# Starting the counted-group work earlier at a lower rate, and reordering the side work inside each group's sums

A Trainium2 kernel in Tile, reviewed for correctness before it was run.

## The reference

~~~python
import numpy as np
import jax
import jax.numpy as jnp
def _softmax(x, axis=-1):
    return jax.nn.softmax(x, axis=axis)
def _gelu(x):
    return jax.nn.gelu(x, approximate=True)
def _silu(x):
    return jax.nn.silu(x)
def _sigmoid(x):
    return jax.nn.sigmoid(x)
def _layernorm(x, axis=-1, eps=1e-05):
    m = jnp.mean(x, axis=axis, keepdims=True)
    v = jnp.var(x, axis=axis, keepdims=True)
    return (x - m) / jnp.sqrt(v + eps)
def _scatter_add(tgt, idx, src, axis=0):
    return tgt.at[idx].add(src)
def _segment_sum(src, seg, n):
    return jax.ops.segment_sum(src, seg, n)
kernel_name = 'mk_gnn_preln_d1_gnn_r8_3d1fe4'
def setup_inputs(seed: int=0):
    np.random.seed(seed)
    _w = jnp.asarray
    def _rec_inputs():
        import jax
        import jax.numpy as jnp
        _gk = jax.random.key(seed)
        x = -0.0002117 + 1 * jax.random.normal(jax.random.fold_in(_gk, 1), (12500, 256), jnp.float32)
        src = jax.random.randint(jax.random.fold_in(_gk, 2), (200000,), 0, 12500, jnp.int32)
        dst = jax.random.randint(jax.random.fold_in(_gk, 3), (200000,), 0, 12500, jnp.int32)
        _o = jnp.argsort(dst, stable=True)
        src = src[_o]
        dst = dst[_o]
        return (x, src, dst)
    x, src, dst = _rec_inputs()
    def _L0_gnn_setup():
        import jax, jax.numpy as jnp
        import numpy as np
        N = 12500
        D = 256
        E = 37500
        BN_EPS = 1e-05
        def _batchnorm(x, gamma, beta):
            mean = jnp.mean(x, axis=0)
            var = jnp.var(x, axis=0)
            return (x - mean) * jax.lax.rsqrt(var + BN_EPS) * gamma + beta
        key = jax.random.key(seed)
        ks = jax.random.split(key, 8)
        h = jax.random.normal(ks[0], (N, D), dtype=jnp.float32)
        edge_index = jax.random.randint(ks[1], (2, E), 0, N, dtype=jnp.int64)
        W1 = jax.random.normal(ks[2], (D, 2 * D), dtype=jnp.float32) / np.sqrt(D)
        b1 = jnp.zeros((2 * D,), dtype=jnp.float32)
        g1 = jnp.ones((2 * D,), dtype=jnp.float32)
        bt1 = jnp.zeros((2 * D,), dtype=jnp.float32)
        W2 = jax.random.normal(ks[3], (2 * D, D), dtype=jnp.float32) / np.sqrt(2 * D)
        b2 = jnp.zeros((D,), dtype=jnp.float32)
        g2 = jnp.ones((D,), dtype=jnp.float32)
        bt2 = jnp.zeros((D,), dtype=jnp.float32)
        eps_gin = jnp.zeros((), dtype=jnp.float32)
        return {'h': h, 'edge_index': edge_index, 'W1': W1, 'b1': b1, 'g1': g1, 'bt1': bt1, 'W2': W2, 'b2': b2, 'g2': g2, 'bt2': bt2, 'eps_gin': eps_gin}
    _L0_gnn_all = _L0_gnn_setup()
    _L0_gnn_in = {k: v for k, v in _L0_gnn_all.items() if k in ('W1', 'b1', 'g1', 'bt1', 'W2', 'b2', 'g2', 'bt2', 'eps_gin')}
    del _L0_gnn_all
    return {'x': x, 'src': src, 'dst': dst, 'L0_gnn_W1': _L0_gnn_in['W1'], 'L0_gnn_b1': _L0_gnn_in['b1'], 'L0_gnn_g1': _L0_gnn_in['g1'], 'L0_gnn_bt1': _L0_gnn_in['bt1'], 'L0_gnn_W2': _L0_gnn_in['W2'], 'L0_gnn_b2': _L0_gnn_in['b2'], 'L0_gnn_g2': _L0_gnn_in['g2'], 'L0_gnn_bt2': _L0_gnn_in['bt2'], 'L0_gnn_eps_gin': _L0_gnn_in['eps_gin']}
def reference(x, src, dst, L0_gnn_W1, L0_gnn_b1, L0_gnn_g1, L0_gnn_bt1, L0_gnn_W2, L0_gnn_b2, L0_gnn_g2, L0_gnn_bt2, L0_gnn_eps_gin):
    import jax
    import jax.numpy as jnp
    def _L0_gnn_ref(h, edge_index, W1, b1, g1, bt1, W2, b2, g2, bt2, eps_gin):
        import jax, jax.numpy as jnp
        import numpy as np
        N = 12500
        D = 256
        E = 37500
        BN_EPS = 1e-05
        def _batchnorm(x, gamma, beta):
            mean = jnp.mean(x, axis=0)
            var = jnp.var(x, axis=0)
            return (x - mean) * jax.lax.rsqrt(var + BN_EPS) * gamma + beta
        src, dst = (edge_index[0], edge_index[1])
        agg = jax.ops.segment_sum(h[src], dst, num_segments=N)
        z = (1.0 + eps_gin) * h + agg
        t = jnp.dot(z, W1) + b1
        t = jax.nn.relu(_batchnorm(t, g1, bt1))
        conv_out = jnp.dot(t, W2) + b2
        out = jax.nn.relu(_batchnorm(conv_out + h, g2, bt2))
        return out
    edge_index = jnp.stack([src, dst])
    h = jnp.maximum(_layernorm(x, axis=-1), 0.0)
    x = x + _L0_gnn_ref(h, edge_index, L0_gnn_W1, L0_gnn_b1, L0_gnn_g1, L0_gnn_bt1, L0_gnn_W2, L0_gnn_b2, L0_gnn_g2, L0_gnn_bt2, L0_gnn_eps_gin)
    return x
_drawn_inputs = setup_inputs
def setup_inputs(seed=0):
    import zlib
    import numpy as np
    out = dict(_drawn_inputs(seed))
    spreads = {'L0_gnn_b1': (0.0, 0.8),
     'L0_gnn_g1': (1.0, 0.2),
     'L0_gnn_bt1': (0.0, 0.302),
     'L0_gnn_b2': (0.0, 0.8),
     'L0_gnn_g2': (1.0, 0.2),
     'L0_gnn_bt2': (0.0, 0.1)}
    factors = {}
    for name, (base, spread) in spreads.items():
        noise = np.random.default_rng([zlib.crc32(name.encode()), seed]).standard_normal(out[name].shape)
        drawn = base * np.exp(spread * noise) if base else spread * noise
        out[name] = jnp.asarray(drawn.astype(out[name].dtype))
    for name, factor in factors.items():
        out[name] = (out[name] * factor).astype(out[name].dtype)
    return out
~~~

## The kernel before

This version passed the check below.

Parts that the change does not touch are left out, as marked.

~~~python
import functools
from contextlib import ExitStack
import concourse.bass as bass
import concourse.tile as tile
from concourse import mybir
from concourse._compat import with_exitstack
F32 = mybir.dt.float32
F32R = mybir.dt.float32r
BF16 = mybir.dt.bfloat16
I32 = mybir.dt.int32
AF = mybir.ActivationFunctionType
OP = mybir.AluOpType
PSUM = bass.MemoryType.PSUM
DRAM = bass.MemoryType.DRAM
P = 128
R = 4
EPS = 1e-5
GT = 12
MARGIN = 64
AHEAD = 4
LEAD = 30
EARLY = 2
FRONT = 2
RING = 4
LOW = 8
XIN = 1
COUNTED = tuple(range(41, 131, 9))
WINDOWS = 4
BLOCKS = 8
BEGIN = 31
RATE = 1.6
COPIES = 2
GROUP = 4
GAHEAD = 3
CLOSE = 5
@with_exitstack
def kernel_body(
    ctx: ExitStack,
    tc: tile.TileContext,
    x: bass.AP,
    src: bass.AP,
    dst: bass.AP,
    w1: bass.AP,
    b1: bass.AP,
    g1: bass.AP,
    bt1: bass.AP,
    w2: bass.AP,
    b2: bass.AP,
    g2: bass.AP,
    bt2: bass.AP,
    eps_gin: bass.AP,
    out: bass.AP,
):
    nc = tc.nc
    N, D = x.shape
    E = src.shape[0]
    H = w1.shape[1]
    DC = D // P
    HC = H // P
    CH = P * R
    NCH = -(-N // CH)
    assert N % R == 0 and E // P >= LEAD * GT
    chunks = []
    for g in range(NCH):
        rows = min(CH, N - g * CH)
        chunks.append((g * CH, rows // R))
    NTILE = -(-E // P)
    full_tiles = E // P
    left = E - full_tiles * P
    NG = -(-NTILE // GT)
    assert max(LEAD, NCH) < NG - CLOSE
    STEP = -(-N * P * GT // E)
    WIDE = P + 2 * MARGIN
    NBLK = -(-max(NTILE, NG * GT) // P)
    PU = -(-max(NTILE, NG * GT) // NBLK)
    NC = len(COUNTED)
    WT, WD = GT // WINDOWS, P // WINDOWS
    NB = -(-N // P)
    NS = -(-NB // BLOCKS)
    c_first, c_every = COUNTED[0], COUNTED[1] - COUNTED[0]
    def counted_of(v):
        return v[:, c_first : COUNTED[-1] + 1 : c_every]
    def tiles_of(v):
        return counted_of(v[:, : NG * GT].rearrange("p (g t) -> p g t", t=GT))
    consts = ctx.enter_context(tc.tile_pool(name="consts", bufs=1))
    dram = ctx.enter_context(tc.tile_pool(name="dram", bufs=1, space=DRAM))
    h_one = dram.tile([N, D], F32, name="h_one")
    def move(eng, sb, table, g, store):
        n0, w = chunks[g]
        full = w - w % 16
        for p0, p1 in ((0, full), (full, w)):
            if p0 == p1:
                continue
            side = table[n0 + p0 * R : n0 + p1 * R, :].rearrange("(p c) d -> p c d", c=R)
            if store:
                eng.dma_start(side, sb[p0:p1])
            else:
                eng.dma_start(sb[p0:p1], side)
    jp = consts.tile([P, P], I32, name="jp")
    nc.gpsimd.iota(jp, pattern=[[1, P]], base=0, channel_multiplier=-1)
    ident = consts.tile([P, P], F32, name="ident")
    diagonal = nc.vector.tensor_scalar(ident, jp, 0.0, None, op0=OP.is_equal)
    ones = consts.tile([P, 1], F32, name="ones")
    nc.vector.memset(ones, 1.0)
    epst = consts.tile([P, 1], F32, name="epst")
    nc.vector.memset(epst, EPS)
    srcT = consts.tile([P, NBLK * P], I32, name="srcT")
    dstT = consts.tile([P, NBLK * P], F32, name="dstT")
    shift = consts.tile([P, NG], F32, name="shift")
    base = consts.tile([P, NG], F32, name="base")
    flag = consts.tile([1, 1], I32, name="flag")
    inner = consts.tile([P, NC, GT], F32, name="inner")
    col_i = consts.tile([P, WIDE], I32, name="col_i")
    row_i = consts.tile([P, 1], I32, name="row_i")
    srcE = consts.tile([P, EARLY * GT], I32, name="srcE")
    srcF = consts.tile([P, 1], I32, name="srcF")
    lands = [
        (consts.tile([P, LOW, D], F32, name=f"gta{k}"), consts.tile([P, GT - LOW, D], F32, name=f"gtb{k}"))
        for k in range(EARLY)
    ]
    early = [((0, LOW, a), (LOW, GT, b)) for a, b in lands]
    def slots(ga, t, n=1):
        for lo, hi, tile_ in ga:
            if lo <= t < hi:
                assert t + n <= hi
                return tile_[:, t - lo : t - lo + n, :]
    def slot(ga, t):
        return slots(ga, t)[:, 0, :]
    def relative(to, start):
        nc.vector.tensor_tensor(
            to[:, : NG * GT].rearrange("p (g t) -> p g t", t=GT),
            dstT[:, : NG * GT].rearrange("p (g t) -> p g t", t=GT),
            start.unsqueeze(2).to_broadcast([P, NG, GT]),
            op=OP.subtract,
        )
    gin = consts.tile([P, 1], F32, name="gin")
    gin1 = consts.tile([P, 1], F32, name="gin1")
    w1s = consts.tile([P, DC, H], F32, name="w1s")
    w2s = consts.tile([P, HC, D], F32, name="w2s")
    vec_list = [(b1, HC), (g1, HC), (bt1, HC), (b2, DC), (g2, DC), (bt2, DC)]
    VN = sum(n for _, n in vec_list)
    vrows = consts.tile([VN, P], F32, name="vrows")
    vcols = consts.tile([P, VN], F32, name="vcols")
    vec = []
    at = 0
    for _, n in vec_list:
        vec.append(vcols[:, at : at + n])
        at += n
    b1c, g1c, bt1c, b2c, g2c, bt2c = vec
    with ExitStack() as es:
        raw = es.enter_context(tc.tile_pool(name="raw", bufs=1))
        ps_t = es.enter_context(tc.tile_pool(name="ps_t", bufs=3, space=PSUM))
        ps_v = es.enter_context(tc.tile_pool(name="ps_v", bufs=1, space=PSUM))
        PART = NBLK * P
        whole = E // PART
        rest = E - whole * PART
        assert PU <= P and whole == PU - 1
        nc.scalar.dma_start(srcF, src[(GT - 1) * P : GT * P].rearrange("(p o) -> p o", o=1))
        ahead = raw.tile([EARLY * GT, P], I32, name="ahead")
        nc.sync.dma_start(ahead, src[: EARLY * GT * P].rearrange("(p e) -> p e", e=P))
        aheadf = raw.tile([EARLY * GT, P], F32, name="aheadf")
        with tc.issue_after(diagonal.ins):
            nc.vector.tensor_copy(aheadf, ahead)
        pe = ps_v.tile([P, EARLY * GT], F32, name="pe")
# ... lines 165 to 175 left out
        pv = ps_v.tile([P, VN], F32, name="pv")
        with tc.issue_after(turned.ins):
            nc.tensor.transpose(pv, vrows, ident[:VN, :VN])
        with tc.issue_after(placed.ins):
            nc.vector.tensor_scalar(gin1, gin, 1.0, None, op0=OP.add)
            raws = {}
            for name, arr in (("d", dst), ("s", src)):
                raws[name] = ti = raw.tile([P, PART], I32, name="rawi_" + name)
# ... lines 184 to 192 left out
            for name, to in (("d", dstT), ("s", srcT)):
                tf = raw.tile([P, PART], F32, name="rawf_" + name)
                columns = to[:, : PU * NBLK].rearrange("p (q b) -> p b q", b=NBLK)
                for b0 in range(0, NBLK, 4):
# ... lines 197 to 201 left out
                    pt = ps_t.tile([P, 4, P], F32, name="pt")
# ... lines 203 to 208 left out
        first = raw.tile([P, P], F32, name="first")
        nc.gpsimd.memset(first, 0.0)
        nc.gpsimd.memset(first[0:1, :], 1.0)
        pb = ps_v.tile([P, NG], F32, name="pb")
# ... lines 213 to 216 left out
        place = raw.tile([P, NG], I32, name="place")
# ... lines 218 to 229 left out
        rel = raw.tile([P, NG * GT], F32, name="rel")
        relative(rel, pb)
        pw = ps_v.tile([P, NC, WINDOWS], F32, name="pw")
# ... lines 233 to 242 left out
        below = raw.tile([P, NG * GT], F32, name="below")
        top = raw.tile([P, 4], F32, name="top")
        cnt = raw.tile([P, 8], F32, name="cnt")
        nc.vector.memset(cnt, 0.0)
        ends = raw.tile([P, 3], F32, name="ends")
        for k, end in enumerate((P, 2 * MARGIN + 1, WD)):
            nc.vector.memset(ends[:, k : k + 1], float(1 - end))
        zero = raw.tile([P, 1], F32, name="zero")
# ... lines 251 to 267 left out
        pc = ps_v.tile([P, 8], F32, name="pc")
        nc.tensor.matmul(pc[:1, :], lhsT=ones, rhs=cnt, start=True, stop=True)
        both = raw.tile([1, 8], F32, name="both")
        nc.vector.tensor_copy(both, pc[:1, :])
        some = raw.tile([1, 1], F32, name="some")
# ... lines 273 to 281 left out
    st1 = consts.tile([P, HC, NCH, 6], F32, name="st1")
    st2 = consts.tile([P, DC, NCH, 6], F32, name="st2")
    mv1 = consts.tile([P, HC, 2], F32, name="mv1")
    mv2 = consts.tile([P, DC, 2], F32, name="mv2")
# ... lines 286 to 295 left out
    def norm(pool, st, mv, count, gamma, beta, bias, tag, upto=1):
        for f in range(count):
            nc.vector.bn_aggr(mv[:, f, :], st[:, f, upto - 1 :, :].rearrange("p g s -> p (g s)"))
        sc = pool.tile([P, count], F32, name="sc" + tag)
        of = pool.tile([P, count], F32, name="of" + tag)
        sd = pool.tile([P, count], F32, name="sd" + tag)
        mean = pool.tile([P, count], F32, name="mean" + tag)
# ... lines 303 to 319 left out
    def layernorm(ln, xt, w, ht):
        st = ln.tile([P, R, 6], F32, name="st")
        mv = ln.tile([P, R, 2], F32, name="mv")
# ... lines 323 to 325 left out
        sd = ln.tile([P, R], F32, name="sd")
        nc.scalar.activation(sd[:w], mv[:w, :, 1], AF.Sqrt, bias=epst[:w])
        rs = ln.tile([P, R], F32, name="rs")
        nc.vector.reciprocal(rs[:w], sd[:w])
        nb = ln.tile([P, R], F32, name="nb")
# ... lines 331 to 337 left out
    def fast():
# ... lines 339 to 357 left out
        with ExitStack() as fs:
            keep = fs.enter_context(tc.tile_pool(name="keep", bufs=1))
            norm1 = [keep.tile([P, HC], F32, name=name) for name in ("sc1", "of1", "sd1", "mean1")]
# ... lines 361 to 365 left out
            h_cols = dram.tile([NCH, P, DC, CH], F32, name="h_cols")
            t_tab = dram.tile([NCH, P, HC, CH], F32, name="t_tab")
            h_one = dram.tile([NB * P, D], F32, name="h_one")
            with ExitStack() as es:
                rows_pool = es.enter_context(tc.tile_pool(name="rows", bufs=RING))
                side_pool = es.enter_context(tc.tile_pool(name="side", bufs=1))
                sel = es.enter_context(tc.tile_pool(name="sel", bufs=2))
                zcp = es.enter_context(tc.tile_pool(name="zc", bufs=4))
                tsp = es.enter_context(tc.tile_pool(name="ts", bufs=4))
                ps_i = es.enter_context(tc.tile_pool(name="ps_i", bufs=1, space=PSUM))
                ps_s = es.enter_context(tc.tile_pool(name="ps_s", bufs=2, space=PSUM))
                ps_z = es.enter_context(tc.tile_pool(name="ps_z", bufs=2, space=PSUM))
                ps_t = es.enter_context(tc.tile_pool(name="ps_t2", bufs=2, space=PSUM))
                ps_u = es.enter_context(tc.tile_pool(name="ps_u", bufs=1, space=PSUM))
                es.enter_context(tc.manual_schedule())
                lead = [rows_pool.tile([P, GT, D], F32, name="gt") for _ in range(RING)]
                more = [side_pool.tile([P, GT, D], F32, name=f"more{k}") for k in range(RING)]
# ... lines 383 to 392 left out
                near_pe = ps_i.tile([P, WIDE + NG], F32, name="col")
# ... lines 394 to 396 left out
                row = keep.tile([P, 1], F32, name="row")
# ... lines 398 to 401 left out
                def look(v, pairs, tag, k):
                    n = 2 * pairs
                    st = sel.tile([P, n, 3], F32, name="st" + tag, bufs=3)
# ... lines 405 to 415 left out
                def root(tag, k):
                    st = moments[tag, k]
                    sd = sel.tile([P, st.shape[1]], F32, name="sd" + tag, bufs=3)
                    nc.scalar.activation(sd, st[:, :, 2], AF.Sqrt, bias=epst, scale=1.0 / D)
                    moments[tag, k] = st, sd
                def scale(tag, k):
                    st, sd = moments.pop((tag, k))
                    n = st.shape[1]
                    rs = sel.tile([P, n], F32, name="rs" + tag, bufs=3)
                    nc.vector.reciprocal(rs, sd)
                    nb = sel.tile([P, n], F32, name="nb" + tag, bufs=3)
# ... lines 427 to 439 left out
                def next_ph():
                    turns.append(ps_u if len(turns) % 3 == 2 else ps_t)
                    return turns[-1].tile([P, CH], F32, name="ph")
# ... lines 443 to 485 left out
                landing = [tc.alloc_semaphore(f"whole{k}") for k in range(AHEAD + 1 + RING)]
                inside = tc.alloc_semaphore("inside")
# ... lines 488 to 490 left out
                def gather(i):
                    t0, n = groups[i]
                    k = i % (AHEAD + 1)
                    if i >= LEAD:
                        ga = ((0, GT, rows_pool.tile([P, GT, D], F32, name="gt")),)
# ... lines 496 to 528 left out
                def z_load(c):
                    n = chunks[c][1] * R
                    zc[c] = zcp.tile([P, DC, CH], F32, name="zc")
# ... lines 532 to 535 left out
                def edges(i):
# ... lines 537 to 539 left out
                    ohs[i] = sel.tile([P, GT, P], F32, name="oh", bufs=FRONT + 2)
# ... lines 541 to 548 left out
                def sum_place(i):
                    if not halves:
                        pair = ps_s.tile([P, 2, D], F32, name="ps")
# ... lines 552 to 574 left out
                def edges_at(i):
                    t0, n = groups[i]
                    w = width(i)
                    off = sel.tile([P, 1], F32, name="off")
                    nc.vector.tensor_sub(off, shift[:, i : i + 1], row)
                    to = sel.tile([P, GT], F32, name="to")
# ... lines 581 to 583 left out
                    for k in range(0, n, per):
                        m = min(per, n - k)
                        oh = sel.tile([P, GT, P], F32, name="oh", bufs=FRONT + 2)
# ... lines 587 to 594 left out
                def sums_at(i, among=()):
                    t0, n = groups[i]
                    ga, oh, w = gathered.pop(i), ohs.pop(i), width(i)
                    if i < NG - 1:
                        pz = [ps_s.tile([P, 2, D], F32, name="ps")[:, 0, :] for _ in range(DC)]
                    else:
                        pz = [ps_z.tile([P, DC, WIDE], F32, name="pz2")[:, 0, :] for _ in range(DC)]
# ... lines 602 to 612 left out
                def hold(i):
# ... lines 614 to 616 left out
                    zss[i] = sel.tile([P, D], F32, name="zs", bufs=3)
                    copy = nc.vector.tensor_copy if i >= LEAD else nc.scalar.copy
                    copy(zss[i], summed.pop(i))
                def spots(i):
                    ats[i] = sel.tile([P, WIDE], F32, name="at", bufs=3)
                    n = width(i)
                    nc.vector.tensor_scalar(ats[i][:, :n], col[:, :n], shift[:, i : i + 1], None, op0=OP.is_equal)
                def put(i):
                    zs, at = zss.pop(i), ats.pop(i)
                    pz = ps_z.tile([P, DC, WIDE], F32, name="pz2")
# ... lines 627 to 643 left out
                def slice_of(c, f, apart=False):
                    n = chunks[c][1] * R
                    if apart or c == NCH - 1 and f >= 2:
                        ph = ps_z.tile([P, DC, WIDE], F32, name="pz2").rearrange("p d w -> p (d w)")
# ... lines 648 to 662 left out
                def keep_t(c, f, ph, copy, eng):
                    n = chunks[c][1] * R
                    ts = tsp.tile([P, CH], F32, name="ts")
# ... lines 666 to 693 left out
                offsets = sel.tile([P, NS], F32, name="offsets", bufs=1)
                block = sel.tile([P, NC, GT], F32, name="block", bufs=1)
                key = sel.tile([P, NC, GT], F32, name="key", bufs=1)
# ... lines 697 to 700 left out
                plan, strips, turns_of = {}, [(k, s) for k in range(NC) for s in range(NS)], 0
                for i in range(BEGIN, NG - CLOSE):
                    if i not in COUNTED:
                        turns_of += 1
                        upto = min(int(turns_of * RATE), len(strips))
                        done = sum(len(v) for v in plan.values())
                        plan[i] = strips[done:upto]
# ... lines 708 to 731 left out
                        nc.vector.tensor_tensor(
                            lows[k % 2],
                            col[:, :P].unsqueeze(1).to_broadcast([P, GT, P]),
                            block[:, k, :].unsqueeze(2).to_broadcast([P, GT, P]), op=OP.is_equal,
                        )
                    n = blocks(s) * WD
                    nc.vector.tensor_tensor(
                        marks[(k * NS + s) % 3][:, :, :n],
                        col[:, :n].unsqueeze(1).to_broadcast([P, GT, n]),
                        keys[k % 2][:, s, :].unsqueeze(2).to_broadcast([P, GT, n]), op=OP.is_equal,
                    )
                    m = k * NS + s
                    nc.sync.dma_start(
                        nodes_of[m % 3][:, : blocks(s), :], h_blocks[:, s * BLOCKS : s * BLOCKS + blocks(s), :]
                    )
                def count(k, s):
                    n = blocks(s) * WD
                    low, marked = lows[k % 2], marks[(k * NS + s) % 3]
                    for v in range(WINDOWS // 2):
                        ph = ps_t.tile([P, CH], F32, name="ph")
                        for w in range(2):
                            for t in range(WT):
                                j = (2 * v + w) * WT + t
                                nc.tensor.matmul(
                                    ph[:, w * strip : w * strip + n], lhsT=low[:, j, :], rhs=marked[:, j, :n],
                                    start=(t == 0), stop=(t == WT - 1),
                                )
                        found[k, s, v] = ph
                def take_counts(k, s):
                    b = blocks(s)
                    to = counts[(k * NS + s) % 2]
                    for v in range(WINDOWS // 2):
                        ph = found.pop((k, s, v))
                        nc.scalar.copy(
                            to[:, :b, 2 * v * WD : 2 * (v + 1) * WD].rearrange("p a (w d) -> p w a d", w=2),
                            ph.rearrange("p (w a d) -> p w a d", w=2, d=WD)[:, :, :b, :],
                        )
                def count_of(k, s):
                    count(k, s)
                    take_counts(k, s)
                totals = []
                def weigh(k, s):
                    m = k * NS + s
                    if s == 0:
                        totals[:] = [ps_u.tile([P, CH], F32, name="ph")]
                    total = totals[0][:, :D]
                    for a in range(blocks(s)):
                        nc.tensor.matmul(
                            total, lhsT=counts[m % 2][:, a, :], rhs=nodes_of[m % 3][:, a, :],
                            start=(s == 0 and a == 0), stop=(s == NS - 1 and a == blocks(s) - 1),
                        )
                    if s == NS - 1:
                        nc.scalar.copy(held[k % 2], total)
                def first(c):
                    return min(i for i in range(NG) if c in reach(i))
                def last(c):
                    return max(i for i in range(NG) if c in reach(i))
                for g in range(3):
                    x_chunk(g)
                for i in range(EARLY, min(AHEAD, NG)):
                    gather(i)
                for i in range(FRONT):
                    edges(i)
                for k in range(2):
                    look(gathered[k], GT // 2, "g", k)
                    root("g", k)
                scale("g", 0)
                relus(gathered[0], GT, gathered[0], "g", 0)
                look_chunk(0)
                root("c", 0)
                queue, loads, scales, taken = [], {}, {}, []
                for c in range(NCH):
                    k = min(max(first(c) - 2, c + 2), NG - CLOSE - 1)
                    loads.setdefault(k, []).append(c)
                    scales.setdefault(min(max(first(c) + 1, c + 3), NG - CLOSE), []).append(c)
                    assert c + 1 < k <= first(c) + 4 and c < LEAD - AHEAD
                added = whole = 0
                for i in range(NG - CLOSE):
                    before = added
                    if next_of(i) is not None:
                        gather(next_of(i))
                    if 0 < i <= NCH:
                        turn(i - 1)
                    if i + 1 < LEAD:
                        scale("g", i + 1)
                    if i < NCH:
                        scale("c", i)
                    edges(i + FRONT)
                    if i >= 2:
                        spots(i - 2)
                        hold(i - 2)
                    if i + 1 < LEAD:
                        relus(gathered[i + 1], GT, gathered[i + 1], "g", i + 1)
                    if i < NCH:
                        h_chunk(i)
                    if i + 2 < LEAD:
                        look(gathered[i + 2], GT // 2, "g", i + 2)
                        root("g", i + 2)
                    if i + 1 < NCH:
                        look_chunk(i + 1)
                        root("c", i + 1)
                    for c, f in taken:
                        if i > LEAD:
                            take(c, f, nc.vector.tensor_copy, nc.sync)
                        else:
                            take(c, f)
                    while added <= i - 4:
                        add(added)
                        added += 1
                    if 0 < i <= NCH:
                        turn_out(i - 1)
                    if i < NCH:
                        h_rows(i)
                    for c in scales.get(i, ()):
                        z_scale(c)
                    def puts():
                        if i >= 3:
                            put(i - 3)
                    while last(whole) < before:
                        queue += [(whole, f) for f in range(HC)]
                        whole += 1
                    taken = queue[:1]
                    queue = queue[1:]
                    def slice_ups():
                        for c, f in taken:
                            slice_of(c, f, i >= LEAD)
                    works = [puts, slice_ups]
                    for one in plan.get(i, ()):
                        works.append(functools.partial(count_of, *one))
                        if strips.index(one):
                            works.append(functools.partial(weigh, *strips[strips.index(one) - 1]))
                        if one == strips[-1]:
                            works.append(functools.partial(weigh, *one))
                    sums(i, works)
                    if i + 1 == BEGIN:
                        prepare()
                    for one in plan.get(i + 1, ()):
                        mark(*one)
                    for c in loads.get(i, ()):
                        z_load(c)
                near = NG - CLOSE - 2
                for c, f in taken:
                    take(c, f)
                put(near - 1)
                for i in range(near, NG - CLOSE):
                    spots(i)
                DIRECT = NG - 2
                for i in range(NG - CLOSE, NG + 1):
                    if next_of(i) is not None:
                        gather(next_of(i))
                    if i == DIRECT - 1:
                        for part, place in enumerate(pair0):
                            nc.sync.dma_start(place, t_tab[part // 2, :, part % 2 * DC : part % 2 * DC + DC, :])
                    if i < DIRECT:
                        spots(i)
                    if i + FRONT < DIRECT:
                        edges(i + FRONT)
                    if DIRECT <= i + 1 < NG:
                        edges_at(i + 1)
                    for c in scales.get(i, ()):
                        z_scale(c)
                    if i == NG - 1:
                        assert whole == NCH - 1
                        sums_at(i)
                        merge(st1, mv1, HC, NCH - 1)
                    while near < i:
                        if near < DIRECT:
                            hold(near)
                        while added < near - 1:
                            add(added)
                            added += 1
                        if near < DIRECT:
                            put(near)
                        near += 1
                    while added < near:
                        add(added)
                        added += 1
                    while whole < NCH and last(whole) < added:
                        queue += [(whole, f) for f in range(HC)]
                        whole += 1
                    def slice_and_take(c, f):
                        slice_of(c, f)
                        take(c, f)
                    ready = [functools.partial(slice_and_take, c, f) for c, f in queue if c < NCH - 1]
                    if i == DIRECT:
                        sums_at(i, ready)
                    else:
                        for work in ready:
                            work()
                        if (NCH - 1, 0) in queue:
                            finish(NCH - 1)
                        if i < DIRECT:
                            sums(i)
                    queue = []
                assert added == near == NG and whole == NCH and not zc, list(zc)
            tin = fs.enter_context(tc.tile_pool(name="tin", bufs=1, reuse_waits="tile"))
            ax, az, by, bv = ([], [], [], [])
            for k in range(2):
                for side, name in ((ax, "ax"), (az, "az"), (by, "by"), (bv, "bv")):
                    side.append(tin.tile([P, DC, CH], F32, name=f"{name}{k}"))
            ax.append(tin.tile([P, DC, CH], F32, name="ax2"))
            mid = tin.tile([P, DC, CH], F32, name="mid")
            cuts = tin.tile([P, 2, CH], F32, name="cuts")
            both = tin.tile([P, 2, CH], F32, name="third")
            third = both[:, 0, :]
            mix = tin.tile([P, 4, DC, P], F32, name="mix")
            last_t = tin.tile([P, chunks[-1][1] * R], F32, name="last_t")
            late = fs.enter_context(tc.tile_pool(name="late", bufs=1, reuse_waits="tile"))
            assert NCH % 2 and all(w == P for _, w in chunks[:-1])
            twos = [late.tile([P, DC, 2 * CH], F32, name=f"yT{k}") for k in range(NCH // 2)]
            yT = [twos[g // 2][:, :, g % 2 * CH : (g % 2 + 1) * CH] for g in range(NCH - 1)]
            yT.append(late.tile([P, DC, chunks[-1][1] * R], F32, name="yT_last"))
            xin = fs.enter_context(tc.tile_pool(name="xin", bufs=XIN, reuse_waits="tile"))
            xrs = {}
            def rows_in(flat, at=0, c=R):
                return flat[:, at : at + c * D].rearrange("p (c d) -> p c d", d=D)
            def by_four(eng, sb, table, g, store):
                if len(parts[g]) < R:
                    carry(eng, sb, table, g, store)
                    return
                side = table[chunks[g][0] : chunks[g][0] + CH, :].rearrange("(p c) d -> p c d", c=R)
                if store:
                    eng.dma_start(side, sb)
                else:
                    eng.dma_start(sb, side)
            fs.enter_context(tc.manual_schedule())
            with tc.tile_pool(name="ps_y", bufs=2, space=PSUM, reuse_waits="tile") as ps_y:
                w11, w12 = (w2s[:, :DC, d * P : (d + 1) * P] for d in range(DC))
                w21, w22 = (w2s[:, DC:, d * P : (d + 1) * P] for d in range(DC))
                t1, t2, t3, t4 = (mix[:, k] for k in range(4))
                nc.gpsimd.tensor_sub(t1, w12, w11)
                nc.gpsimd.tensor_sub(t2, w22, t1)
                nc.gpsimd.tensor_sub(t3, w22, w12)
                nc.gpsimd.tensor_sub(t4, w21, t2)
                PAIRS = NCH // 2
                short = chunks[-1][1] * R
                dead = st1.rearrange("p f g s -> p (f g s)")
                lasts = [last_t, col_i.bitcast(F32)[:, :short]]
                lasts += [dead[:, k * short : (k + 1) * short] for k in range(HC - 2)]
                def raw(p):
                    return (ax[p % 3], az[p % 2], by[p % 2], bv[p % 2]) if p else pair0
                def t_load(p, part):
                    g, f = 2 * p + part // 2, part % 2 * DC
                    nc.sync.dma_start(raw(p)[part], t_tab[g, :, f : f + DC, :])
                def relu(p, part):
                    t = raw(p)[part]
                    for k in range(DC):
                        f = part % 2 * DC + k
                        nc.scalar.activation(
                            t[:, k, :], t[:, k, :], AF.Relu, bias=of1[:, f : f + 1], scale=sc1[:, f : f + 1]
                        )
                def h_load(eng, g):
                    eng.dma_start(yT[g], h_cols[g, :, :, : chunks[g][1] * R])
                def x_load(eng, g, place):
                    xrs[g] = place
                    by_four(eng, place, x, g, store=False)
                def flat(t):
                    return t.rearrange("p a b -> p (a b)")
                places = [xin.tile([P, R, D], F32, name="xr") for _ in range(XIN)]
                places += [lands[k][1] for k in range(EARLY)]
# ... lines 992 to 997 left out
                def one():
                    return ps_y.tile([P, CH], F32, name="one")
                def two(name, bufs):
                    return ps_y.tile([P, DC, CH], F32, name=name, bufs=bufs)
# ... lines 1002 to 1127 left out
                norm2 = [late.tile([P, DC], F32, name=name) for name in ("sc2", "of2", "sd2", "mean2")]
# ... lines 1129 to 1146 left out
            with tc.tile_pool(name="ps_o", bufs=4, space=PSUM, reuse_waits="tile") as ps_o:
# ... lines 1148 to 1160 left out
                for g in order[:4]:
                    turned[g] = ps_o.tile([P, R, D], F32, name="po")
                    turn_back(g, 0)
                for k, g in enumerate(order):
# ... lines 1165 to 1168 left out
                    if k >= 4:
                        turned[g] = ps_o.tile([P, R, D], F32, name="po")
# ... lines 1171 to 1190 left out
    def general():
        NT = -(-(N + P + 1) // P) * P
        agg = [dram.tile([NT, D], F32, name=f"agg{k}") for k in range(COPIES)]
        with ExitStack() as gs_:
            keep = gs_.enter_context(tc.tile_pool(name="gkeep", bufs=1))
            lower = keep.tile([P, P], F32, name="lower")
            nc.vector.tensor_scalar(lower, jp, 0.0, None, op0=OP.is_le)
            spare_i = keep.tile([P, 1], I32, name="spare_i")
            nc.gpsimd.iota(spare_i, pattern=[[0, 1]], base=N, channel_multiplier=1)
            spare = keep.tile([P, 1], F32, name="spare")
            nc.vector.tensor_copy(spare, spare_i)
            awayT = keep.tile([P, NBLK * P], F32, name="awayT")
            if left:
                full = keep.tile([P, 1], F32, name="full")
# ... lines 1205 to 1208 left out
            with tc.tile_pool(name="gln", bufs=3) as ln, tc.tile_pool(name="zer", bufs=1) as zp:
                ZW = 10 * D
                zeros = zp.tile([P, ZW], F32, name="zeros")
# ... lines 1212 to 1223 left out
                for g in range(NCH):
                    w = chunks[g][1]
                    xt = ln.tile([P, R, D], F32, name="gxt")
                    move(nc.sync, xt, x, g, store=False)
                    ht = ln.tile([P, R, D], F32, name="ght")
                    layernorm(ln, xt, w, ht)
                    move(nc.sync, ht, h_one, g, store=True)
                    hg = ln.tile([P, R, D], F32, name="hg")
                    nc.scalar.activation(hg[:w], ht[:w], AF.Copy, scale=gin1[:w])
                    move(nc.scalar, hg, agg[0], g, store=True)
            with ExitStack() as es:
                ps_row = es.enter_context(tc.tile_pool(name="ps_row", bufs=2, space=PSUM))
                ps_sum = es.enter_context(tc.tile_pool(name="ps_sum", bufs=4, space=PSUM))
                gat = es.enter_context(tc.tile_pool(name="ggat", bufs=(GAHEAD + 2) * GROUP))
                sel = es.enter_context(tc.tile_pool(name="gsel", bufs=3))
                acc = es.enter_context(tc.tile_pool(name="acc", bufs=4))
# ... lines 1240 to 1242 left out
                def gather(i):
                    t0, n = groups[i]
                    gs = []
                    for t in range(t0, t0 + n):
                        gt = gat.tile([P, D], F32, name="ggt")
# ... lines 1248 to 1253 left out
                def add_up(i):
                    q, n = groups[i]
                    row = ps_row.tile([P, GROUP, P], F32, name="row")
# ... lines 1257 to 1260 left out
                    same = sel.tile([P, GROUP, P], F32, name="same")
                    cnt = sel.tile([P, GROUP], F32, name="gcnt")
# ... lines 1263 to 1267 left out
                    shift = sel.tile([P, GROUP], F32, name="shift")
# ... lines 1269 to 1271 left out
                    idx = sel.tile([P, GROUP], I32, name="idx", bufs=4)
# ... lines 1273 to 1275 left out
                    for j0 in range(0, n, 2):
                        m = min(2, n - j0)
                        ps = ps_sum.tile([P, 2, D], F32, name="ps")
# ... lines 1279 to 1282 left out
                        sm = acc.tile([P, 2, D], F32, name="sm")
# ... lines 1284 to 1297 left out
            zT = [keep.tile([P, DC, w * R], F32, name=f"zT{g}") for g, (_, w) in enumerate(chunks)]
            with tc.tile_pool(name="zin", bufs=3) as zin, tc.tile_pool(
                name="gps_z", bufs=2, space=PSUM
            ) as ps_z, tc.tile_pool(name="gps_h", bufs=4, space=PSUM) as ps_h:
                for g in range(NCH):
# ... lines 1303 to 1305 left out
                    for k in range(COPIES):
                        zt = zin.tile([P, R, D], F32, name=f"zin{k}")
# ... lines 1308 to 1311 left out
                    pz = ps_z.tile([P, DC, CH], F32, name="gpz")
# ... lines 1313 to 1319 left out
                    for f in range(HC):
                        ph = ps_h.tile([P, CH], F32, name="gph")
# ... lines 1322 to 1328 left out
            with tc.tile_pool(name="hin", bufs=3) as hin, tc.tile_pool(name="gtsb", bufs=2) as tsb, tc.tile_pool(
                name="ps_h2", bufs=4, space=PSUM
            ) as ps_h, tc.tile_pool(name="gps_y", bufs=4, space=PSUM) as ps_y:
                for g in range(NCH):
                    w = chunks[g][1]
                    n = w * R
                    hh = hin.tile([P, R, D], F32, name="hh")
                    move(nc.sync, hh, h_one, g, store=False)
                    tT = tsb.tile([P, HC, CH], F32, name="gtT")
                    for f in range(HC):
                        ph = ps_h.tile([P, CH], F32, name="ph2")
# ... lines 1340 to 1347 left out
                    for d in range(DC):
                        py = ps_y.tile([P, CH], F32, name="gpy")
# ... lines 1350 to 1362 left out
            with tc.tile_pool(name="gxin", bufs=4) as xin, tc.tile_pool(name="gysb", bufs=3) as ysb, tc.tile_pool(
                name="gps_o", bufs=3, space=PSUM
            ) as ps_o:
                for g in range(NCH):
                    w = chunks[g][1]
                    n = w * R
                    xt = xin.tile([P, R, D], F32, name="gxr")
                    move(nc.sync, xt, x, g, store=False)
                    yr = ysb.tile([P, DC, CH], F32, name="gyr")
# ... lines 1372 to 1375 left out
                    po = ps_o.tile([P, R, D], F32, name="gpo")
# ... lines 1377 to 1381 left out
                    ot = ysb.tile([P, R, D], F32, name="got")
# ... lines 1383 to 1389 left out
_INS = [
# ... lines 1391 to 1393 left out
def kernel(**inputs):
# ... lines 1395 to 1401 left out
    for name in _INS:
# ... lines 1403 to 1406 left out
        args.append(nc.dram_tensor(f"in_{name}_dram", a.shape, _mybir.dt.from_np(a.dtype), kind="ExternalInput").ap())
    shape = tuple(inputs["x"].shape)
    args.append(nc.dram_tensor("out_0_dram", shape, _mybir.dt.float32, kind="ExternalOutput").ap())
# ... lines 1410 to 1414 left out
~~~

## The change

The kernel replaces the row gather of ten groups with counting matmuls: one-hot marks give edge counts per node block, and the counts weigh the stored rows of `h_one`. The change starts this work three trips earlier (`BEGIN = 28`) and thins it to `RATE = 1.55` strips per trip, so that TensorE carries a more even load. It also puts each trip's first count ahead of the `put`, and the weighing of the previous strip ahead of the slice of the first dense layer. ScalarE then has time to copy counts out of PSUM while TensorE does other work.

~~~diff
--- before.py
+++ after.py
@@ -26,10 +26,10 @@
 XIN = 1
 COUNTED = tuple(range(41, 131, 9))
 WINDOWS = 4
 BLOCKS = 8
-BEGIN = 31
-RATE = 1.6
+BEGIN = 28
+RATE = 1.55
 COPIES = 2
 GROUP = 4
 GAHEAD = 3
 CLOSE = 5
@@ -854,15 +854,19 @@
                     queue = queue[1:]
                     def slice_ups():
                         for c, f in taken:
                             slice_of(c, f, i >= LEAD)
-                    works = [puts, slice_ups]
+                    works, others = [], [puts, slice_ups]
                     for one in plan.get(i, ()):
                         works.append(functools.partial(count_of, *one))
+                        works += others[:1]
                         if strips.index(one):
                             works.append(functools.partial(weigh, *strips[strips.index(one) - 1]))
+                        works += others[1:]
+                        others = []
                         if one == strips[-1]:
                             works.append(functools.partial(weigh, *one))
+                    works += others
                     sums(i, works)
                     if i + 1 == BEGIN:
                         prepare()
                     for one in plan.get(i + 1, ()):
~~~

## The check

The check is the build for the chip, then a run in the instruction-level simulator with its race detector on. The run must end, and the outputs must be finite and agree with the reference within bounds. The ways it can end:

A. it passes
B. a data race: two accesses to the same memory (SBUF, PSUM or DRAM) that nothing orders, a PSUM bank conflict among them
C. a semaphore race: a wait that different increments can meet, or an increment or clear that is not ordered with a wait and can change what the wait sees
D. deadlock or hang: instructions wait on each other for ever, whether the build finds the cycle, the simulator stops, or the run times out
E. NaN or inf turns up in an output or on the way
F. wrong values: finite, but they differ from the reference by more than the check allows
G. a read of memory that was never written or still holds another tile's data, or an access out of bounds
H. the build refuses the kernel: no space, an operand or instruction that the hardware rules do not allow, or a check of the builder such as low-precision accumulation
I. the chip stops the program with an error

## The review, before the run

Numbers used: NG = 131, `range(NG - CLOSE)` has 126 trips, NCH = 25, HC = 4, NS = 13, NC = 10, so there are 130 strips.

**Plan deadlines: safe.** There are 98 trips from 28 to 125, less 10 counted, giving 88 turns. Turn 84 reaches int(130.2) = 130. Before counted group 41+9k there are 13+8k turns, and 13(k+1)+1 strips are needed so that `weigh(k, 12)` has run. For k=0 that is 20 against 14. For k=7 it is 106 against 105, and for k=8 it is 119 against 118. For k=9 all 130 are done by trip 120. `hold(i - 2)` adds two trips of slack.

**The works list: safe as a list.** A trip with an empty plan still gets `works += others`. `others = []` prevents a second put or slice. The put and slice still allocate `pz2` in the same order.

**`h_one` reads: safe.** `h_rows(24)` is emitted in trip 24 and the first `mark` at the end of trip 27. Strip 12, which reads the last blocks, is marked at trip 35.

**Aliased buffers: some doubt.** No tile call is shown for `marks`, `lows` or `nodes_of`. `marks` has the 12x256 shape of the `more` tiles. If lead groups 28 or 29 land in `more`, `mark` at trips 27 and 28 would overwrite rows not yet summed. The lines that map lead groups to tiles are not shown.

**PSUM slots: least trust.** The pools take 1+2+2+2+1 = 8 banks, so nothing is spare. `weigh` takes the only `ps_u` slot at s == 0 (`totals[:] = [ps_u.tile([P, CH], F32, name="ph")]`). It keeps that slot until `nc.scalar.copy(held[k % 2], total)` at s == 12, about eight trips later.

The other user of `ps_u` is `next_ph`, which picks it when `len(turns) % 3 == 2`. In the `range(NG - CLOSE)` trips, slices avoid `next_ph` only through `slice_of(c, f, i >= LEAD)`, with LEAD = 30. The old BEGIN = 31 kept counting behind that switch. Now trips 28 and 29 count while slices still go through `next_ph`.

Working trip 29:
- `plan[28]` is strips[0:1] and `plan[29]` is strips[1:3]. Trip 29 therefore runs count(0,1), puts, weigh(0,0), slice_ups, count(0,2), weigh(0,1).
- Group windows start at about 96i-64, so `last(c)` is 5, 11, 16, 21 for chunks 0 to 3. `before` is i-4, so the chunks queue at trips 10, 16, 21, 26. Chunk 3 is sliced in trips 26 to 29, and trip 29 does have slice (3,3).
- Earlier `next_ph` calls: 25 chunk turns need two 512-column banks each, which is 50. There are 15 earlier slices, giving 65. 65 % 3 = 2, so slice (3,3) asks for `ps_u`.

weigh(0,0) has just opened `ps_u`. The slice's first matmul waits for a release that follows weigh(0,12). That matmul group sits behind the slice on TensorE, whose matmuls run in program order. This is a cycle.

If hidden code makes a different number of `next_ph` calls, the slice gets a `ps_t` slot held until `take` in trip 30. count(0,2) then has to pass both halves through the other slot, which may work because ScalarE's copy of the first half can free it. Trip 28 is harmless: call 64 gives `ps_t`, and only one count precedes it.

**Semaphores:** the gather semaphores (`landing`, `inside`) and their counts are not touched.

**Numerics:** per-group accumulation order is unchanged, and nothing new divides or takes a root.

The estimate depends on `turn` using two `next_ph` banks and the hidden else branch of `slice_of` using `next_ph`. Both fit the three-slot rotation. Tile's slot allocation would find the cycle at build.

A 0.20, B 0.03, C 0.01, D 0.64, E 0.01, F 0.06, G 0.02, H 0.02, I 0.01

Forecast: D

## The result

The version deadlocked.

~~~text
DeadlockException: Deadlock detected!
Tile gt_3767 (needed by I-3770, InstDMACopy from kernel.py::502) is waiting for a slot of tag 'gt' (without tag= or offset=, a tile's tag is its name) of pool 'rows' (bufs=4); all of that tag's slots are held by gt_3471, gt_3561, gt_362, gt_3664.
Tile ph_3850 (needed by I-3851, InstMatmult from kernel.py::651) is waiting for a slot of tag 'ph' (without tag= or offset=, a tile's tag is its name) of pool 'ps_u' (bufs=1); all of that tag's slots are held by ph_3840.
If the tiles on a line above must be live at the same time, raise bufs= for their tag or give some of them another tag.
  line 1414, in kernel: with _tile.TileContext(nc) as tc:
~~~

## The repair

A later version passed the same check. Against the failing version:

~~~diff
--- before.py
+++ after.py
@@ -848,19 +848,19 @@
                         if i >= 3:
                             put(i - 3)
                     while last(whole) < before:
                         queue += [(whole, f) for f in range(HC)]
                         whole += 1
                     taken = queue[:1]
                     queue = queue[1:]
                     def slice_ups():
                         for c, f in taken:
-                            slice_of(c, f, i >= LEAD)
+                            slice_of(c, f, i > NCH)
                     works, others = [], [puts, slice_ups]
                     for one in plan.get(i, ()):
                         works.append(functools.partial(count_of, *one))
                         works += others[:1]
                         if strips.index(one):
                             works.append(functools.partial(weigh, *strips[strips.index(one) - 1]))
                         works += others[1:]
                         others = []
                         if one == strips[-1]:
~~~

## Why

The cycle is over the single `ps_u` slot, tag `ph`. In the printed lines two users take it. One is `next_ph`, which picks `ps_u` when `len(turns) % 3 == 2`. The other is `weigh`, with `totals[:] = [ps_u.tile([P, CH], F32, name="ph")]` at s == 0. A total keeps the slot until `nc.scalar.copy(held[k % 2], total)` under `if s == NS - 1`, that is until strip 12.

**Trip.** With `BEGIN = 28` and `RATE = 1.55`, `plan[28]` is strips[0:1] and `plan[29]` is strips[1:3], since int(1.55) = 1 and int(3.1) = 3. In trip 28 `strips.index(one)` is 0, so nothing is weighed. In trip 29 the first entry has index 1, so `weigh(0, 0)` runs there. The new order places it before the slice: count, `puts`, weigh, then `works += others[1:]`, which is `slice_ups`. The slice call still says `i >= LEAD`. 29 >= 30 is false, so the slice goes through `next_ph`.

**Holder and waiter.** ph_3840 comes first in code order and ph_3850 ten numbers later. Eight matmuls of an eight-block strip fit as 3841 to 3848. The waiter I-3851 is a matmul at line 651, just after the `ps_z` branch of `slice_of`. The holder cannot be an earlier slice. At most one slice runs per trip (`taken = queue[:1]`), and successive `gt` numbers, which look like one gather per trip, lie 90 to 103 apart. `turn` ended in trip 25. So ph_3840 is the total and ph_3850 the slice's tile.

The slice's matmul waits for the total to be released. That needs `weigh(0, 1)` to `weigh(0, 12)` and the copy, all later in code. Their matmuls stand behind the slice's in TensorE's order, so neither can proceed.

**The `gt` line.** gt_3767 comes after all four of its holders in code order. Three of these look like the gathers of groups 30 to 32, and gt_362 like one of the `lead` tiles. They look to be freed by sums on TensorE, which is stopped. The repair changes nothing in `rows`, so this wait is a consequence. Which sum frees gt_362 stands in lines left out.

**Before.** With `BEGIN = 31` the first weigh fell in trip 32. By then `i >= LEAD` had already moved the slices to `ps_z`.

**The repair.** Only `slice_of(c, f, i > NCH)` changed. NCH is 25, and the last `turn` of the main loop is `turn(24)` in trip 25. From trip 26 to the end of the main loop (trip 125), slices take `pz2` from `ps_z`, and the last total closes in trip 120, so none asks for `ps_u` while a total is open. This cures the fault: the two users no longer overlap in time, and no check is relaxed. It also keeps slices off `ps_t` while counts use it.

`BEGIN = 28`, `RATE` and the new works order all stay in the passing version. The cause is therefore the pairing of the earlier start with the old threshold. RATE plays no part here, since int(3.2) is also 3. Whether the old works order with BEGIN = 28 would deadlock is not settled. The slice would then take `ps_u` before the weigh, so the holder and the waiter would change places. Not run.

## On a chip

The build stops, so no program reaches a chip. The same order carried by semaphores would hang TensorE, because the Trainium skill's TensorE page (Matmul & The Clock Gate) says matmuls stay in program order, so the later weighing matmuls cannot pass the waiting slice.

## The review in hindsight

The forecast was right and the cause was named. The deciding step was to set the range of the new plan against the untouched threshold: "Now trips 28 and 29 count while slices still go through `next_ph`." Working trip 29 entry by entry then gave the order `weigh(0,0)` before `slice_ups`, and "weigh(0,0) has just opened `ps_u`" gave the holder.

The landing on `ps_u` rested on "65 % 3 = 2", built from an assumed two `next_ph` calls per turn and estimated values of `last(c)`. The review marked the two-calls assumption as unproven. The tool's message confirms the pool, not each term of that count.

The doubt over aliased `marks` and `more` is closed by the later version, which passed with `BEGIN = 28`. The `gt` wait was not foreseen, but it follows from the same stop.

## What to carry to other kernels

When a phase is moved earlier, list every threshold elsewhere in the loop that kept other users off its buffers, and compare each with the new first trip. For a slot with bufs=1 that is held over several trips, look for any other taker between its first write and its last read. Under `tc.manual_schedule()`, work this out trip by trip in the order TensorE receives its matmuls, because there a waiting matmul also stops those behind it, which may be the ones that would free its slot.
